# A change to a kernel

A Trainium2 kernel in raw Bass. Each change is traced through the code before it is run; then its result is given, and at the end why.

## The inputs

From the reference program:

~~~python
kernel_name = 'mk_conv_preact_d2_conv_nchw256_r2_3f93f1'
~~~

The reference program's inputs, by name, type and shape:

~~~text
x: float32 [2, 128, 32, 32]
L0_conv_Wq: float32 [8, 16, 16]
L0_conv_bq: float32 [8, 16]
L0_conv_Wk: float32 [8, 16, 16]
L0_conv_bk: float32 [8, 16]
L0_conv_Wv: float32 [8, 16, 16]
L0_conv_bv: float32 [8, 16]
L0_conv_Wp: float32 [8, 16, 16]
L0_conv_bp: float32 [8, 16]
L1_conv_conv_w: float32 [128, 1, 7, 7]
L1_conv_conv_b: float32 [128]
L1_conv_ln_g: float32 [128]
L1_conv_ln_b: float32 [128]
L1_conv_w1: float32 [128, 512]
L1_conv_b1: float32 [512]
L1_conv_w2: float32 [512, 128]
L1_conv_b2: float32 [128]
~~~

## The kernel

This version passes the check below. Parts that the changes do not touch are left out, as marked.

~~~python
from contextlib import ExitStack
import concourse.bass as bass
from concourse import mybir
F32 = mybir.dt.float32
BF16 = mybir.dt.bfloat16
ACT = mybir.ActivationFunctionType
ALU = mybir.AluOpType
AX = mybir.AxisListType
P = 128
B = 2
HEADS, D = 8, 16
SIDE = 32
N = SIDE * SIDE
T = B * HEADS
NT = N // P
HALF = N // 2
PARTS = 3
# ... lines 18 to 21 left out
SCALE = float(D) ** -0.5
VW = 32
PR = 4
KS = 7
PAD = KS // 2
WIDE = SIDE + 2 * PAD
PADDED = WIDE * WIDE
SHIFTS = 4
CG = P // SHIFTS
GROUPS = P // CG
SPAN = 2
# ... lines 33 to 41 stand in the diff
C_TAPS = C_MASK + CG
C_CONV = C_TAPS + TAPS
C_COLS = C_CONV + KS * KS
(V_BQ, V_BK, V_BP, V_CB, V_G, V_B, V_B2, V_B1) = range(C_COLS, C_COLS + 8)
C_END = V_B1 + FC
MIDDLE = T // 4 + 1
# ... lines 48 to 53 stand in the diff
        def sem(name):
            return ctx.enter_context(nc.semaphore(name))
        xs = sb("xs", [P, B, N])
        xn = sb("xn", [P, B, N])
        w = sb("w", [P, C_END])
        bv = sb("bv", [1, P])
# ... lines 60 to 62 left out
        ks = sb("ks", [P, T * N], BF16)
        va = sb("va", [P, T * NT * VW])
        pr = sb("pr", [P, PR, N])
# ... lines 66 to 73 left out
        ot = sb("ot", [P, NT, T * D])
        oc = sb("oc", [P, B, N])
        x1 = xs
        xpad = sb("xpad", [P, PADDED + SHIFTS])
        xr = sb("xr", [P, GROUPS, PADDED + SHIFTS])
# ... lines 79 to 86 stand in the diff
        warm = sb("warm", [P, HALF], BF16)
        b1s = sb("b1s", [P, FC])
        w1s = sb("w1s", [P, HID])
        w1g = sb("w1g", [P, HID])
        w2s = sb("w2s", [P, FC, P])
        ps = ctx.enter_context(nc.psum_tensor("ps", [P, 8, HALF], F32))
        sm = [ps[:, 2 * i:2 * i + 2, :].rearrange("p a n -> p (a n)") for i in range(2)]
        st = [ps[:, 4 + i, :] for i in range(2)]
        pv = ps[:, 6, :]
        mi = ps[:, 7, :]
# ... lines 97 to 99 left out
        acc = [spare[:, b * N:(b + 1) * N] for b in range(B)]
        acc_pool = spare[:, 2 * N:3 * N]
        product = spare[:, 3 * N:4 * N]
        y = [rest[:, b, :] for b in range(B)]
        whole = part[:, :, :, :].rearrange("p i n c -> p (i n c)").bitcast(F32)
        yc = [whole[:, b * N:(b + 1) * N] for b in range(B)]
# ... lines 106 to 117 stand in the diff
        ones = w[:, C_ONES:C_ONES + P]
        spreadm = ones
        def vec(c, n=1):
# ... lines 121 to 128 stand in the diff
            if full not in made:
                made[full] = sem(full)
            return made[full]
        s_ready = sem("s_ready")
        max_done = sem("max_done")
# ... lines 134 to 140 left out
        u_ready = sem("u_ready")
        ot_ready = sem("ot_ready")
        rd_ready = sem("rd_ready")
        ot_done = sem("ot_done")
        block = ctx.enter_context(nc.Block())
        def later(t, n):
# ... lines 147 to 154 stand in the diff
            nc.vector.bn_aggr(chan[:, :], stats[:, :]).then_inc(S("gn_chan"), 1)
            v.wait_ge(S("gn_mean"), n + 1)
            v.wait_ge(S("gn_chan"), n + 1)
            nc.vector.tensor_copy(mean[:, :], mi[:, 2 * n:2 * n + 1]).then_inc(S("gn_mean2"), 1)
            v.wait_ge(S("gn_mean2"), n + 1)
            nc.vector.tensor_tensor(dev[:, :], chan[:, 0:1], mean[:, :], ALU.subtract).then_inc(S("gn_dev"), 1)
            v.wait_ge(S("gn_dev"), n + 1)
            nc.vector.scalar_tensor_tensor(out=spread[:, :], in0=dev[:, :], scalar=dev[:, 0:1], in1=chan[:, 1:2],
                                           op0=ALU.mult, op1=ALU.add).then_inc(S("gn_spread"), 1)
# ... lines 164 to 173 stand in the diff
            nc.tensor.matmul(mi[:, 2 * n:2 * n + 1], group, chan[:, 0:1], start=True, stop=True).then_inc(S("gn_mean"), 1)
            t.wait_ge(S("gn_spread"), n + 1)
            nc.tensor.matmul(mi[:, 2 * n + 1:2 * n + 2], group, spread[:, :], start=True, stop=True)\
                .then_inc(S("gn_var"), 1)
        def gn_pool(g, n):
            ve, rs = gn_tiles[n][4:6]
            g.wait_ge(S("gn_ve"), n + 1)
            nc.gpsimd.tensor_tensor(rs[:, :], ve[:, :], power[:, 0:1], ALU.pow).then_inc(S("gn_rstd"), 1)
        @block.sync
        def _(sp):
# ... lines 184 to 189 left out
            def fetch_stack(b, lo, hi, done):
                for n in range(PARTS):
                    for i, (order, dst) in enumerate(((Q_ORDER, qs), (K_ORDER, ks))):
                        sp.wait_ge(S(f"sent{i}{n}", b), 16)
                        for g in range(STACK // D):
                            if order[g] == n:
                                sp.dma_start(
                                    dst[g * D:(g + 1) * D, (b * HEADS + lo) * N:(b * HEADS + hi) * N]
                                    .rearrange("d (h n) -> d h n", n=N),
                                    parts_dram[i, b, n, lo:hi].rearrange("h d n -> d h n")).then_inc(done, 16)
            sp.dma_start(xs[:, 0, :], x[0]).then_inc(S("x", 0), 16)
            sp.dma_start(w[:, :], wpack).then_inc(S("w"), 16)
            sp.dma_start(xs[:, 1, :], x[1]).then_inc(S("x", 1), 16)
            sp.dma_start(bv[:, :], bvrow).then_inc(S("bv"), 16)
            sp.dma_start(ks[STACK:ROWS, :], ones3).then_inc(S("kones"), 16)
            send_parts(0)
            fetch_stack(0, 0, 2, S("stack_first"))
            fetch_stack(0, 2, HEADS, S("stack", 0))
            sp.dma_start(w1s[:, :], w1).then_inc(S("w12"), 16)
            sp.dma_start(w2s[:, :, :], w2.rearrange("(f p) c -> p f c", p=P)).then_inc(S("w12"), 16)
            def row_max(s, r):
# ... lines 211 to 235 stand in the diff
            nc.gpsimd.memset(zeros[:, :], 0.0).then_inc(S("power"), 1)
            nc.gpsimd.memset(warm[:, :], 0.0).then_inc(S("warm"), 1)
# ... lines 238 to 240 left out
            g.wait_ge(S("power"), 2)
            g.wait_ge(S("w"), 16)
            nc.gpsimd.tensor_copy(idb[:, :], ident).then_inc(S("idb"), 1)
            for b in range(B):
                gn_pool(g, b)
            nc.gpsimd.memset(xpad[:, :], 0.0).then_inc(S("xpad0"), 1)
# ... lines 247 to 250 left out
            def split_max(s, r):
                if later(s, 2):
                    g.wait_ge(mt_ready, s - 1)
                g.wait_ge(max_done, NT * s + NT)
                hi, mid, lo = (mparts[:, r, n * NT:(n + 1) * NT] for n in range(PARTS))
                nc.gpsimd.tensor_tensor(hi, zeros[:, :], mx[:, r, :], ALU.subtract).then_inc(m_step, 1)
                g.wait_ge(m_step, 5 * s + 1)
                nc.gpsimd.tensor_tensor(mres[:, r, :], mx[:, r, :], hi, ALU.add).then_inc(m_step, 1)
                g.wait_ge(m_step, 5 * s + 2)
                nc.gpsimd.tensor_tensor(mid, zeros[:, :], mres[:, r, :], ALU.subtract).then_inc(m_step, 1)
                g.wait_ge(m_step, 5 * s + 3)
                nc.gpsimd.tensor_tensor(mlast[:, r, :], mres[:, r, :], mid, ALU.add).then_inc(m_step, 1)
                g.wait_ge(m_step, 5 * s + 4)
# ... lines 264 to 302 stand in the diff
            nc.scalar.activation(loaded[:, :], zeros[:, 0:1], ACT.Exp).then_inc(S("loaded"), 1)
            a.wait_ge(S("w"), 16)
            a.wait_ge(S("va0"), 2)
            for b in range(B):
                for i in range(2):
# ... lines 308 to 310 left out
                    nc.scalar.activation(part[:, i, 0, :], sm[i], ACT.Identity, bias=vec(V_BQ + i)).then_inc(S(f"part{i}0", b), 1)
                a.wait_ge(S("projv", b), 1)
                for c in range(2):
                    for j in range(4):
                        last = nc.scalar.activation(
# ... lines 316 to 318 left out
                last.then_inc(S("va", b), 1)
            def copy_max(s, r):
# ... lines 321 to 323 left out
                nc.scalar.activation(mrows[:, r, :], mt, ACT.Copy).then_inc(mt_done, 1)
            def copy_u(t, r):
                a.wait_ge(pv_done, NT * t + NT)
# ... lines 327 to 334 stand in the diff
                            a.wait_ge(pv_done, NT * t + (j - PR + 1))
                        nc.scalar.activation(pr[:, j % PR, c * HALF:(c + 1) * HALF], st[c], ACT.Exp,
                                             scale=SCALE).then_inc(exp_done, 1)
                    if j == 0 and later(t, 1):
                        copy_u(t - 1, 1 - r)
                    if j == 3 and not last:
                        copy_max(t + 1, 1 - r)
            def finish(b):
                a.wait_ge(S("ot_T", b), 1)
                nc.scalar.activation(oc[:, b, :], sm[0], ACT.Copy).then_inc(S("oc", b), 1)
            copy_max(0, 0)
            head(0, 0)
            head(1, 1)
            with a.Fori(1, MIDDLE) as pair:
                head(2 * pair, 0)
                head(2 * pair + 1, 1)
# ... lines 351 to 371 stand in the diff
                for i in range(2):
                    v.wait_ge(S(f"proj{i}", b), 1)
                    v.wait_ge(S(f"part{i}0", b), 1)
                    nc.vector.scalar_tensor_tensor(out=rest[:, i, :], in0=sm[i], scalar=vec(V_BQ + i),
                                                   in1=part[:, i, 0, :], op0=ALU.add, op1=ALU.subtract)\
                        .then_inc(S(f"rest{i}", b), 1)
            def split_parts(b):
# ... lines 379 to 383 left out
                for i in range(2):
                    v.wait_ge(S(f"part{i}1", b), 1)
                    if b:
                        v.wait_ge(S(f"sent{i}2", b - 1), 16)
# ... lines 388 to 397 stand in the diff
                if i == 0 and later(s, 2):
                    v.wait_ge(m_step, 5 * s - 5)
                nc.vector.tensor_reduce(mx[:, r, i:i + 1], sm[i % 2], AX.X, ALU.max).then_inc(max_done, 1)
            def normalise(t, r):
                v.wait_ge(ot_ready, t + 1)
                nc.vector.reciprocal(rden[:, r, :, :], otp[:, :, :, D]).then_inc(rd_ready, 1)
                v.wait_ge(rd_ready, t + 1)
                nc.vector.tensor_tensor(
                    ot[:, :, bass.ds(t * D, D)].rearrange("p (q k) d -> p q k d", k=2),
                    otp[:, :, :, 0:D],
                    rden[:, r, :, :].rearrange("p q (k a) -> p q k a", a=1).broadcast_to([P, 4, 2, D]), ALU.mult).then_inc(ot_done, 1)
            def head(t, r, ahead=True):
                for i in range(NT):
                    if ahead:
                        maxima(t + 2, r, i)
                    if i == 5 and later(t, 1):
                        normalise(t - 1, 1 - r)
            def finish(b):
                v.wait_ge(S("projp", b), 1)
                nc.vector.scalar_tensor_tensor(out=x1[:, b, :], in0=sm[1], scalar=vec(V_BP), in1=xs[:, b, :],
# ... lines 418 to 452 stand in the diff
                maxima(1, 1, i)
            split_parts(1)
            head(0, 0)
            head(1, 1)
            with v.Fori(1, MIDDLE) as pair:
                head(2 * pair, 0)
                head(2 * pair + 1, 1)
            finish(0)
            for t in range(2 * MIDDLE, 2 * MIDDLE + 2):
                head(t, t % 2)
# ... lines 463 to 511 stand in the diff
                t_.wait_ge(S("xn", b), 1)
# ... lines 513 to 517 left out
                for i in range(2):
                    for c in range(2):
                        last = nc.tensor.matmul(sm[i][:, c * HALF:(c + 1) * HALF], vec(C_WQ + i * P, P),
                                                xn[:, b, c * HALF:(c + 1) * HALF], start=True, stop=True)
                    last.then_inc(S(f"proj{i}", b), 1)
                t_.wait_ge(S("bv"), 16)
                for j in range(NT):
                    o = st[j // 4][:, (j % 4) * P:(j % 4 + 1) * P]
                    nc.tensor.matmul(o, xn[:, b, j * P:(j + 1) * P], vec(C_WV, P), start=True, stop=False)
                    last = nc.tensor.matmul(o, ones[0:1, :], bv[:, :], start=False, stop=True)
# ... lines 528 to 539 left out
            def scores(s, i):
                if not (isinstance(s, int) and NT * s + i < 2):
                    t_.wait_ge(max_done, NT * s + (i - 1))
                for c in range(2):
                    last = nc.tensor.matmul(sm[i % 2][:, c * HALF:(c + 1) * HALF],
# ... lines 545 to 554 left out
            def turn_u(t, r):
                t_.wait_ge(u_ready, t + 1)
                t_.wait_ge(mt_done, T if isinstance(t, int) and t >= T - 2 else t + 3)
                if later(t, 1):
                    t_.wait_ge(ot_done, t)
                for i in range(2):
                    last = nc.tensor.transpose(mi[:, OT_AT + i * P:OT_AT + (i + 1) * P],
                                               u[:, r, i * P:(i + 1) * P], ident)
                last.then_inc(ot_ready, 1)
# ... lines 564 to 570 left out
            def times_v(t, r, j):
                if j == 0:
                    if later(t, 1):
                        t_.wait_ge(u_ready, t)
                t_.wait_ge(exp_done, 2 * NT * t + (2 * j + 2))
                for q in range(4):
                    last = nc.tensor.matmul(pv[q * VW:(q + 1) * VW, 0:2 * P], va[:, (t * NT + j) * VW:(t * NT + j + 1) * VW],
# ... lines 578 to 584 stand in the diff
                    scores_t(t, j)
                    if j:
                        times_v(t, r, j - 1)
                    if j == 2 and not last:
                        turn_max(t + 1, 1 - r)
                    if j == 5 and later(t, 1):
# ... lines 591 to 596 stand in the diff
                t_.wait_ge(max_done, NT * T if b else NT * (2 * MIDDLE + 2))
                for i in range(NT):
                    last = nc.tensor.transpose(
                        sm[0][:, i * P:(i + 1) * P],
                        ot[:, i, b * P:(b + 1) * P], ident)
                last.then_inc(S("ot_T", b), 1)
                t_.wait_ge(S("oc", b), 1)
                for c in range(2):
                    last = nc.tensor.matmul(sm[1][:, c * HALF:(c + 1) * HALF], vec(C_WP, P),
                                            oc[:, b, c * HALF:(c + 1) * HALF], start=True, stop=True)
                last.then_inc(S("projp", b), 1)
# ... lines 608 to 626 left out
            finish(0)
            t_.wait_ge(S("x1", 0), 1)
            for t in range(2 * MIDDLE, 2 * MIDDLE + 2):
                head(t, t % 2)
            gn_pe(t_, B)
# ... lines 632 to 727 stand in the diff
    import concourse.bacc as bacc
# ... lines 729 to 738 left out
    centre = (eye - np.full((P, P), 1.0 / P, f32)).astype(f32)
# ... lines 740 to 769 left out
~~~

## The check

Each version is built for the chip and then run in the instruction-level simulator with its race detector on. The run must end, and the outputs must be finite and agree with the reference within bounds. A version can fail by a data race, a semaphore race, a deadlock, NaN or inf, wrong values, a read of memory that it has not written, or a refusal by the build. The simulator fills memory that was never written with NaN and refuses most reads of bytes that still belong to an earlier tile. The race detector takes semaphore waits and drains, with what follows from them, as order. Queue order serves between TensorE's matmuls and transposes, except in the row-tile case below; on another engine it does not order a compute instruction's write after an earlier compute instruction's read, whatever the distance. It also counts as data races, when nothing orders them, two engines on one PSUM bank and 32-partition quadrant, reads included; two matmuls from different row tiles of one tiling mode into one bank and quadrant; and two Pool instructions in which different Q7 cores both read or both write the same 16 partitions, the cores being counted from each operand's start partition. A wait on an engine's compute instruction covers its earlier compute instructions. Most reads of SBUF or PSUM bytes last written under another tensor's name are refused, padding included.

## Change 1, to the kernel above

~~~diff
--- before.py
+++ after.py
@@ -33,9 +33,11 @@
 TAPS = GROUPS * KS * SPAN
 HID = 4 * P
 FC = HID // P
-PE_ROWS = (4, 3)
-DVE_ROWS = (2, 3)
-POOL_ROWS = (1, 1)
+PE_ROWS = (4, 4)
+DVE_TAPS = (13, 14)
+POOL_TAPS = tuple(KS * KS - KS * PE_ROWS[b] - DVE_TAPS[b] for b in range(B))
+PIECES = ((0, 0, N), (1, 0, HALF), (1, HALF, N))
+TOP = SIDE // 2 + PAD
 GN_EPS = 1e-5
 LN_EPS = 1e-6
 (C_WQ, C_WK, C_WV, C_WP, C_ID, C_CENTRE, C_GROUP, C_MEAN, C_ONES, C_MASK) = range(0, 10 * P, P)
@@ -48,6 +50,7 @@
 OT_AT = 128
 def build(nc, x, wpack, bvrow, ones3, w1, w2, out):
     parts_dram = nc.dram_tensor("parts_dram", (2, B, PARTS, HEADS, D, N), BF16, kind="Internal").ap()
+    pad_dram = nc.dram_tensor("pad_dram", (B, P, PADDED + SHIFTS), F32, kind="Internal").ap()
     with ExitStack() as ctx:
         def sb(name, shape, dt=F32):
             return ctx.enter_context(nc.sbuf_tensor(name, shape, dt))
@@ -79,8 +82,8 @@
         wt = sb("wt", [P, TAPS, CG])
         gn_tiles = [[sb(f"gn{k}_{n}", [P, m]) for n, m in (("stats", 12), ("chan", 2), ("dev", 1), ("spread", 1), ("vareps", 1), ("rstd", 1), ("mean", 1))]
                     for k in range(2 * B)]
-        vareps = sb("vareps", [P, B, NT])
-        rstd = sb("rstd", [P, B, NT])
+        vareps = sb("vareps", [P, len(PIECES), NT])
+        rstd = sb("rstd", [P, len(PIECES), NT])
         zeros = sb("zeros", [P, NT])
         power = sb("power", [P, NT])
         loaded = sb("loaded", [P, 1])
@@ -106,12 +109,18 @@
         sq = y
         yn = xn
         diag = whole[:, B * N:(B + 1) * N]
-        hid = pr
+        hid = [ks[:, 0:HEADS * N].bitcast(F32).rearrange("p (f n) -> p f n", f=FC), pr]
         fin = [oc[:, b, :] for b in range(B)]
         lower = ps[:, 4:6, :].rearrange("p a n -> p (a n)")
-        conv_out = [sm[0], lower]
-        scale_out = [sm[0], lower]
+        conv_out = sm[0]
+        centred = sm[1]
         mlp_out = lower
+        def var_out(k):
+            return sm[0][:, 0:NT] if k == 0 else pv[:, NT * k:NT * k + tiles(k)]
+        def scale_out(k):
+            return sm[1] if k == 0 else mi
+        def tiles(k):
+            return (PIECES[k][2] - PIECES[k][1]) // P
         ident = w[:, C_ID:C_ID + P]
         centre = w[:, C_CENTRE:C_CENTRE + P]
         group = w[:, C_GROUP:C_GROUP + P]
@@ -121,8 +130,13 @@
             return w[:, c:c + n]
         def image(tile):
             return tile.rearrange("p (a c) -> p a c", c=SIDE)
-        def window(dy, dx):
-            return xpad[:, 0:PADDED].rearrange("p (a c) -> p a c", c=WIDE)[:, dy:dy + SIDE, dx:dx + SIDE]
+        def window(k, tap):
+            _, lo, hi = PIECES[k]
+            dy, dx = tap // KS, tap % KS
+            return xpad[:, 0:PADDED].rearrange("p (a c) -> p a c", c=WIDE)[
+                :, lo // SIDE + dy:hi // SIDE + dy, dx:dx + SIDE]
+        def weight(tap):
+            return w[:, C_CONV + tap:C_CONV + tap + 1]
         made = {}
         def S(name, b=None):
             full = name if b is None else f"{name}_{b}"
@@ -147,8 +161,8 @@
             return not isinstance(t, int) or t >= n
         def gn_dve(v, n, source, arrived, dest, done):
             stats, chan, dev, spread, ve, rs, mean = gn_tiles[n]
-            v.wait_ge(*arrived)
             for c in range(2):
+                v.wait_ge(*arrived(c))
                 nc.vector.bn_stats(stats[:, 6 * c:6 * c + 6],
                                    source[:, c * HALF:(c + 1) * HALF]).then_inc(S("gn_stats"), 1)
             v.wait_ge(S("gn_stats"), 2 * n + 2)
@@ -164,10 +178,14 @@
             v.wait_ge(S("gn_var"), n + 1)
             nc.vector.tensor_scalar(ve[:, :], mi[:, 2 * n + 1:2 * n + 2], GN_EPS, None, ALU.add).then_inc(S("gn_ve"), 1)
             v.wait_ge(S("gn_rstd"), n + 1)
-            if len(dest.shape) == 3:
-                source = source.rearrange("p (a c) -> p a c", c=SIDE)
-            nc.vector.tensor_scalar(dest, source, mean[:, 0:1], rs[:, 0:1],
-                                    ALU.subtract, ALU.mult).then_inc(done, 1)
+            if len(dest.shape) == 2:
+                nc.vector.tensor_scalar(dest, source, mean[:, 0:1], rs[:, 0:1],
+                                        ALU.subtract, ALU.mult).then_inc(done, 1)
+            else:
+                for c in range(2):
+                    rows = slice(c * SIDE // 2, (c + 1) * SIDE // 2)
+                    nc.vector.tensor_scalar(dest[:, rows, :], image(source)[:, rows, :], mean[:, 0:1], rs[:, 0:1],
+                                            ALU.subtract, ALU.mult).then_inc(done, 1)
         def gn_pe(t, n):
             _, chan, _, spread, _, _, _ = gn_tiles[n]
             t.wait_ge(S("gn_chan"), n + 1)
@@ -211,25 +229,38 @@
                 sp.wait_ge(mt_done, s + 1)
                 sp.dma_start(qs[STACK:ROWS, bass.ds(s * N, N)].rearrange("r (i p) -> r i p", p=P),
                              mrows[:, r, :]).then_inc(s_mrow[r], 16)
+            def replicate(b):
+                ends = (0, TOP * WIDE, (SIDE + PE_ROWS[b] - 1) * WIDE)
+                for h in range(2):
+                    lo, hi = ends[h], ends[h + 1]
+                    sp.wait_ge(S("xpad", b), h + 1)
+                    sp.dma_start(pad_dram[b, :, lo + h * SHIFTS:hi + SHIFTS],
+                                 xpad[:, lo + h * SHIFTS:hi + SHIFTS]).then_inc(S(f"pad_sent{h}", b), 16)
+                for h in range(2):
+                    lo, hi = ends[h], ends[h + 1]
+                    sp.wait_ge(S(f"pad_sent{h}", b), 16)
+                    if b:
+                        sp.wait_ge(S("conv0", b - 1), 1)
+                        sp.wait_ge(S("conv1", b - 1), 1)
+                    for s in range(SHIFTS):
+                        sp.dma_start(xr[s * CG:(s + 1) * CG, :, lo:hi],
+                                     pad_dram[b, :, lo + s:hi + s].rearrange("(g c) n -> c g n", c=CG))\
+                            .then_inc(S(f"rep{h}", b), 16)
             row_max(0, 0)
             row_max(1, 1)
             send_parts(1)
             fetch_stack(1, 0, HEADS, S("stack", 1))
-            with sp.Fori(1, T // 2) as pair:
+            with sp.Fori(1, T // 2 - 1) as pair:
                 row_max(2 * pair, 0)
                 row_max(2 * pair + 1, 1)
-            for b in range(B):
-                sp.wait_ge(S("xpad", b), 1)
-                if b:
-                    sp.wait_ge(S("conv", b - 1), 1)
-                for g in range(GROUPS):
-                    for s in range(SHIFTS):
-                        sp.dma_start(xr[s * CG:(s + 1) * CG, g, 0:PADDED],
-                                     xpad[g * CG:(g + 1) * CG, s:s + PADDED]).then_inc(S("rep", b), 16)
-            for b in range(B):
-                sp.wait_ge(S("fin", b), 1)
-                sp.dma_start(out[b], fin[b]).then_inc(S("out"), 16)
-            sp.wait_ge(S("out"), 16 * B)
+            replicate(0)
+            for s in range(T - 2, T):
+                row_max(s, s % 2)
+            replicate(1)
+            for k, (b, lo, hi) in enumerate(PIECES):
+                sp.wait_ge(S("fin", k), 1)
+                sp.dma_start(out[b][:, lo:hi], fin[b][:, lo:hi]).then_inc(S("out"), 16)
+            sp.wait_ge(S("out"), 16 * len(PIECES))
         @block.gpsimd
         def _(g):
             nc.gpsimd.memset(power[:, :], -0.5).then_inc(S("power"), 1)
@@ -264,39 +295,47 @@
                 nc.gpsimd.tensor_tensor(lo, zeros[:, :], mlast[:, r, :], ALU.subtract).then_inc(m_step, 1)
             split_max(0, 0)
             split_max(1, 1)
-            made_taps = []
-            def conv_taps(b, n):
-                first = KS - POOL_ROWS[b]
-                for k in range(len(made_taps), min(len(made_taps) + n, POOL_ROWS[b] * KS)):
-                    dy, dx = first + k // KS, k % KS
-                    weight = w[:, C_CONV + dy * KS + dx:C_CONV + dy * KS + dx + 1]
+            def conv_taps(lo, hi):
+                for k in range(lo, min(hi, POOL_TAPS[0])):
+                    tap = KS * PE_ROWS[0] + DVE_TAPS[0] + k
                     if k == 0:
-                        g.wait_ge(S("xpad", b), 1)
-                        if b:
-                            g.wait_ge(S("acc", b - 1), 1)
-                        nc.gpsimd.tensor_scalar(image(acc_pool), window(dy, dx), weight, 0.0, ALU.mult, ALU.add)\
-                            .then_inc(S("pool_tap", b), 1)
+                        g.wait_ge(S("xpad", 0), 2)
+                        nc.gpsimd.tensor_scalar(image(acc_pool), window(0, tap), weight(tap), 0.0, ALU.mult, ALU.add)\
+                            .then_inc(S("pool_tap", 0), 1)
                     else:
-                        g.wait_ge(S("pool_tap", b), k)
-                        nc.gpsimd.tensor_scalar(image(product), window(dy, dx), weight, 0.0, ALU.mult, ALU.add)\
-                            .then_inc(S("pool_product", b), 1)
-                        g.wait_ge(S("pool_product", b), k)
-                        nc.gpsimd.tensor_tensor(acc_pool, acc_pool, product, ALU.add).then_inc(S("pool_tap", b), 1)
-                    made_taps.append(k)
+                        g.wait_ge(S("pool_tap", 0), k)
+                        nc.gpsimd.tensor_scalar(image(product), window(0, tap), weight(tap), 0.0, ALU.mult, ALU.add)\
+                            .then_inc(S("pool_product"), 1)
+                        g.wait_ge(S("pool_product"), k)
+                        nc.gpsimd.tensor_tensor(acc_pool, acc_pool, product, ALU.add).then_inc(S("pool_tap", 0), 1)
+            def add_products(h, lo, hi):
+                for k in range(max(lo, 1), min(hi, POOL_TAPS[1])):
+                    m = (POOL_TAPS[1] - 1) * h + k - 1
+                    g.wait_ge(S("act_product"), POOL_TAPS[1] * h + k + 1)
+                    if m:
+                        g.wait_ge(S("pool_tap", 1), m)
+                    half = acc_pool[:, h * HALF:(h + 1) * HALF]
+                    nc.gpsimd.tensor_tensor(half, half, product[:, m % 2 * HALF:(m % 2 + 1) * HALF], ALU.add)\
+                        .then_inc(S("pool_tap", 1), 1)
+            def ln_pow(k):
+                g.wait_ge(S("ln_ve", k), 1)
+                nc.gpsimd.tensor_tensor(rstd[:, k, 0:tiles(k)], vareps[:, k, 0:tiles(k)], power[:, 0:tiles(k)],
+                                        ALU.pow).then_inc(S("ln_rstd", k), 1)
             with g.Fori(1, MIDDLE + 2) as pair:
                 split_max(2 * pair, 0)
                 split_max(2 * pair + 1, 1)
             gn_pool(g, B)
             for s in (T - 2, T - 1):
                 split_max(s, s % 2)
-                conv_taps(0, 2)
-            conv_taps(0, KS * KS)
+                conv_taps(2 * (s - T + 2), 2 * (s - T + 3))
+            conv_taps(4, POOL_TAPS[0])
+            ln_pow(0)
             gn_pool(g, B + 1)
-            made_taps.clear()
-            conv_taps(1, KS * KS)
-            for b in range(B):
-                g.wait_ge(S("ln_ve", b), 1)
-                nc.gpsimd.tensor_tensor(rstd[:, b, :], vareps[:, b, :], power[:, :], ALU.pow).then_inc(S("ln_rstd", b), 1)
+            add_products(0, 0, POOL_TAPS[1])
+            add_products(1, 0, 4)
+            ln_pow(1)
+            add_products(1, 4, POOL_TAPS[1])
+            ln_pow(2)
         @block.scalar
         def _(a):
             a.wait_ge(S("power"), 2)
@@ -327,8 +366,10 @@
                 if later(t, 2):
                     a.wait_ge(ot_ready, t - 1)
                 nc.scalar.activation(u[:, r, :], pv[:, 0:2 * P], ACT.Copy).then_inc(u_ready, 1)
-            def head(t, r, last=False):
+            def head(t, r, last=False, middle=None):
                 for j in range(NT):
+                    if j == 4 and middle:
+                        middle()
                     for c in range(2):
                         a.wait_ge(st_ready, 2 * NT * t + (2 * j + c + 1))
                         if c == 0 and not (isinstance(t, int) and NT * t + j < PR):
@@ -351,21 +392,45 @@
             finish(0)
             for t in range(2 * MIDDLE, T - 2):
                 head(t, t % 2)
+            def ln_square(k):
+                b, lo, hi = PIECES[k]
+                a.wait_ge(S("centred", k), 1)
+                nc.scalar.activation(sq[b][:, lo:hi], centred[:, lo:hi], ACT.Square).then_inc(S("sq", k), 1)
+                nc.scalar.activation(yc[b][:, lo:hi], centred[:, lo:hi], ACT.Copy).then_inc(S("yc", k), 1)
+            def gelus(k):
+                b, lo, hi = PIECES[k]
+                for f in range(FC):
+                    a.wait_ge(S("hid"), FC * k + f + 1)
+                    a.wait_ge(S("b1"), 1)
+                    nc.scalar.activation(hid[b][:, f, lo:hi], sm[f % 2][:, lo:hi], ACT.Gelu,
+                                         bias=b1s[:, f:f + 1]).then_inc(S("gelu"), 1)
+            def products(h, lo, hi):
+                for k in range(lo, min(hi, POOL_TAPS[1])):
+                    tap = KS * PE_ROWS[1] + DVE_TAPS[1] + k
+                    a.wait_ge(S("xpad", 1), 2)
+                    a.wait_ge(S("acc", 0), 1)
+                    if k == 0:
+                        dest = acc_pool[:, h * HALF:(h + 1) * HALF]
+                    else:
+                        m = (POOL_TAPS[1] - 1) * h + k - 1
+                        if m >= 2:
+                            a.wait_ge(S("pool_tap", 1), m - 1)
+                        dest = product[:, m % 2 * HALF:(m % 2 + 1) * HALF]
+                    nc.scalar.activation(image(dest), window(1 + h, tap), ACT.Copy, scale=weight(tap))\
+                        .then_inc(S("act_product"), 1)
             head(T - 2, 0)
-            head(T - 1, 1, last=True)
+            head(T - 1, 1, last=True, middle=lambda: ln_square(0))
             copy_u(T - 1, 1)
-            finish(1)
-            for b in range(B):
-                a.wait_ge(S("centred", b), 1)
-                nc.scalar.activation(sq[b], sm[1], ACT.Square).then_inc(S("sq", b), 1)
-                nc.scalar.activation(yc[b], sm[1], ACT.Copy).then_inc(S("yc", b), 1)
-            for b in range(B):
-                for f in range(FC):
-                    a.wait_ge(S("hid"), FC * b + f + 1)
-                    if b:
-                        a.wait_ge(S("mlp", 0), 1)
-                    a.wait_ge(S("b1"), 1)
-                    nc.scalar.activation(hid[:, f, :], sm[f % 2], ACT.Gelu, bias=b1s[:, f:f + 1]).then_inc(S("gelu"), 1)
+            a.wait_ge(S("ot_T", 1), 1)
+            nc.scalar.activation(oc[:, 1, 0:HALF], lower[:, 0:HALF], ACT.Copy).then_inc(S("oc", 1), 1)
+            gelus(0)
+            products(0, 0, POOL_TAPS[1])
+            products(1, 0, 4)
+            ln_square(1)
+            products(1, 4, POOL_TAPS[1])
+            gelus(1)
+            ln_square(2)
+            gelus(2)
         @block.vector
         def _(v):
             def split_rest(b):
@@ -388,10 +453,10 @@
                     nc.vector.tensor_tensor(part[:, i, 2, :], rest[:, i, :], part[:, i, 1, :], ALU.subtract)\
                         .then_inc(S(f"part{i}2", b), 1)
             v.wait_ge(S("w"), 16)
-            gn_dve(v, 0, xs[:, 0, :], (S("x", 0), 16), xn[:, 0, :], S("xn", 0))
+            gn_dve(v, 0, xs[:, 0, :], lambda c: (S("x", 0), 16), xn[:, 0, :], S("xn", 0))
             split_rest(0)
             split_parts(0)
-            gn_dve(v, 1, xs[:, 1, :], (S("x", 1), 16), xn[:, 1, :], S("xn", 1))
+            gn_dve(v, 1, xs[:, 1, :], lambda c: (S("x", 1), 16), xn[:, 1, :], S("xn", 1))
             split_rest(1)
             def maxima(s, r, i):
                 v.wait_ge(s_ready, NT * s + (i + 1))
@@ -418,35 +483,63 @@
                                                op0=ALU.add, op1=ALU.add).then_inc(S("x1", b), 1)
             def norm_mid(b):
                 if b:
-                    v.wait_ge(S("rep", b - 1), 16 * GROUPS * SHIFTS)
-                    v.wait_ge(S("pool_tap", b - 1), POOL_ROWS[b - 1] * KS)
+                    for h in range(2):
+                        v.wait_ge(S(f"pad_sent{h}", b - 1), 16)
+                    v.wait_ge(S("pool_tap", b - 1), POOL_TAPS[b - 1])
                 v.wait_ge(S("xpad0"), 1)
                 inner = xpad[:, 0:PADDED].rearrange("p (a c) -> p a c", c=WIDE)[:, PAD:PAD + SIDE, PAD:PAD + SIDE]
-                gn_dve(v, B + b, x1[:, b, :], (S("x1", b), 1), inner, S("xpad", b))
-            made_taps = []
-            def conv_taps(b, n):
-                for k in range(len(made_taps), min(len(made_taps) + n, DVE_ROWS[b] * KS)):
-                    dy, dx = PE_ROWS[b] + k // KS, k % KS
-                    weight = w[:, C_CONV + dy * KS + dx:C_CONV + dy * KS + dx + 1]
-                    if k == 0:
-                        v.wait_ge(S("xpad", b), 1)
+                gn_dve(v, B + b, x1[:, b, :], lambda c: (S("x1", b), c + 1 if b else 1), inner, S("xpad", b))
+            def conv_taps(k, lo, hi=None):
+                b, first, end = PIECES[k]
+                before = DVE_TAPS[b] * (k - b)
+                sums = image(acc[b][:, first:end])
+                for n in range(lo, DVE_TAPS[b] if hi is None else min(hi, DVE_TAPS[b])):
+                    tap = KS * PE_ROWS[b] + n
+                    if n == 0:
+                        v.wait_ge(S("xpad", b), 2)
                         if b == 0:
                             v.wait_ge(st_ready, 2 * NT * (HEADS + 1))
-                        nc.vector.tensor_scalar(image(acc[b]), window(dy, dx), weight, vec(V_CB), ALU.mult, ALU.add)\
+                        nc.vector.tensor_scalar(sums, window(k, tap), weight(tap), vec(V_CB), ALU.mult, ALU.add)\
                             .then_inc(S("dve_tap", b), 1)
                     else:
-                        v.wait_ge(S("dve_tap", b), k)
-                        nc.vector.scalar_tensor_tensor(out=image(acc[b]), in0=window(dy, dx), scalar=weight,
-                                                       in1=image(acc[b]), op0=ALU.mult, op1=ALU.add)\
-                            .then_inc(S("dve_tap", b), 1)
-                    made_taps.append(k)
-            def conv_sum(b):
-                v.wait_ge(S("dve_tap", b), DVE_ROWS[b] * KS)
-                v.wait_ge(S("pool_tap", b), POOL_ROWS[b] * KS)
-                nc.vector.tensor_tensor(acc[b], acc[b], acc_pool, ALU.add).then_inc(S("acc", b), 1)
-                v.wait_ge(S("acc", b), 1)
-                v.wait_ge(S("conv", b), 1)
-                nc.vector.tensor_tensor(y[b], conv_out[b], acc[b], ALU.add).then_inc(S("y", b), 1)
+                        v.wait_ge(S("dve_tap", b), before + n)
+                        nc.vector.scalar_tensor_tensor(out=sums, in0=window(k, tap), scalar=weight(tap), in1=sums,
+                                                       op0=ALU.mult, op1=ALU.add).then_inc(S("dve_tap", b), 1)
+            def conv_sum(k):
+                b, lo, hi = PIECES[k]
+                v.wait_ge(S("dve_tap", b), DVE_TAPS[b] * (k - b + 1))
+                v.wait_ge(S("pool_tap", b), (POOL_TAPS[b] - b) * (k - b + 1))
+                nc.vector.tensor_tensor(acc[b][:, lo:hi], acc[b][:, lo:hi], acc_pool[:, lo:hi], ALU.add)\
+                    .then_inc(S("acc", k), 1)
+                v.wait_ge(S("acc", k), 1)
+                v.wait_ge(S(f"conv{lo // HALF}", b), 1)
+                v.wait_ge(S(f"conv{hi // HALF - 1}", b), 1)
+                nc.vector.tensor_tensor(y[b][:, lo:hi], conv_out[:, lo:hi], acc[b][:, lo:hi], ALU.add)\
+                    .then_inc(S("y", k), 1)
+            def ln_root(k):
+                v.wait_ge(S("ln_var", k), 1)
+                nc.vector.tensor_scalar(vareps[:, k, 0:tiles(k)], var_out(k), LN_EPS, None, ALU.add)\
+                    .then_inc(S("ln_ve", k), 1)
+            def ln_diag(k):
+                v.wait_ge(S("ln_rstd", k), 1)
+                if k:
+                    v.wait_ge(S("scale", k - 1), 1)
+                nc.vector.tensor_tensor(
+                    diag[:, 0:tiles(k) * P].rearrange("p (i c) -> p i c", c=P),
+                    ident.rearrange("p (a c) -> p a c", a=1).broadcast_to([P, tiles(k), P]),
+                    rstd[:, k, 0:tiles(k)].rearrange("p (i a) -> p i a", a=1).broadcast_to([P, tiles(k), P]), ALU.mult)\
+                    .then_inc(S("diag", k), 1)
+            def ln_apply(k):
+                b, lo, hi = PIECES[k]
+                v.wait_ge(S("scale", k), 1)
+                v.wait_ge(S("yc", k), 1)
+                nc.vector.tensor_tensor(yn[:, b, lo:hi], yc[b][:, lo:hi], scale_out(k)[:, 0:hi - lo], ALU.mult)\
+                    .then_inc(S("yn", k), 1)
+            def output(k):
+                b, lo, hi = PIECES[k]
+                v.wait_ge(S("mlp", k), 1)
+                nc.vector.scalar_tensor_tensor(out=fin[b][:, lo:hi], in0=mlp_out[:, lo:hi], scalar=vec(V_B2),
+                                               in1=x1[:, b, lo:hi], op0=ALU.add, op1=ALU.add).then_inc(S("fin", k), 1)
             for i in range(NT):
                 maxima(0, 0, i)
             for i in range(NT):
@@ -463,49 +556,44 @@
             norm_mid(0)
             for t in range(2 * MIDDLE + 2, T - 2):
                 head(t, t % 2)
-            conv_taps(0, KS)
-            head(T - 2, 0, ahead=False)
-            conv_taps(0, KS)
-            head(T - 1, 1, ahead=False)
-            conv_taps(0, KS * KS)
-            normalise(T - 1, 1)
             v.wait_ge(S("w12"), 32)
             nc.vector.tensor_scalar(w1g[:, :], w1s[:, :], vec(V_G), None, ALU.mult).then_inc(S("w1g"), 1)
+            conv_taps(0, 0, 3)
             v.wait_ge(S("lnb"), 1)
-            nc.vector.tensor_tensor(b1s[:, :], pv[:, 0:FC], vec(V_B1, FC), ALU.add).then_inc(S("b1"), 1)
-            def ln_root(b):
-                v.wait_ge(S("ln_var", b), 1)
-                nc.vector.tensor_scalar(vareps[:, b, :], pv[:, 32 + NT * b:32 + NT * b + NT], LN_EPS, None, ALU.add)\
-                    .then_inc(S("ln_ve", b), 1)
-                v.wait_ge(S("ln_ve", b), 1)
-                v.wait_ge(S("ln_rstd", b), 1)
-                if b:
-                    v.wait_ge(S("scale", b - 1), 1)
-                nc.vector.tensor_tensor(
-                    diag.rearrange("p (i c) -> p i c", c=P),
-                    ident.rearrange("p (a c) -> p a c", a=1).broadcast_to([P, NT, P]),
-                    rstd[:, b, :].rearrange("p (i a) -> p i a", a=1).broadcast_to([P, NT, P]), ALU.mult)\
-                    .then_inc(S("diag", b), 1)
-            def ln_apply(b):
-                v.wait_ge(S("scale", b), 1)
-                v.wait_ge(S("yc", b), 1)
-                nc.vector.tensor_tensor(yn[:, b, :], yc[b], scale_out[b], ALU.mult).then_inc(S("yn", b), 1)
-            made_taps.clear()
-            finish(1)
+            nc.vector.tensor_tensor(b1s[:, :], sm[1][:, 0:FC], vec(V_B1, FC), ALU.add).then_inc(S("b1"), 1)
+            conv_taps(0, 3, 8)
+            normalise(T - 3, 1)
+            conv_taps(0, 8)
+            conv_sum(0)
+            ln_root(0)
+            ln_diag(0)
+            normalise(T - 2, 0)
+            ln_apply(0)
+            normalise(T - 1, 1)
+            v.wait_ge(S("ot_T", 1), 2)
+            nc.vector.tensor_copy(oc[:, 1, HALF:N], lower[:, HALF:N]).then_inc(S("oc_low"), 1)
+            for c in range(2):
+                v.wait_ge(S("projp", 1), c + 1)
+                cols = slice(c * HALF, (c + 1) * HALF)
+                nc.vector.scalar_tensor_tensor(out=x1[:, 1, cols], in0=lower[:, cols], scalar=vec(V_BP),
+                                               in1=xs[:, 1, cols], op0=ALU.add, op1=ALU.add).then_inc(S("x1", 1), 1)
             norm_mid(1)
-            conv_sum(0)
-            conv_taps(1, 7)
-            ln_root(0)
-            conv_taps(1, 4)
-            ln_apply(0)
-            conv_taps(1, KS * KS)
+            conv_taps(1, 0)
+            output(0)
             conv_sum(1)
+            conv_taps(2, 0, 5)
             ln_root(1)
+            conv_taps(2, 5, 6)
+            ln_diag(1)
+            conv_taps(2, 6, 8)
             ln_apply(1)
-            for b in range(B):
-                v.wait_ge(S("mlp", b), 1)
-                nc.vector.scalar_tensor_tensor(out=fin[b], in0=mlp_out, scalar=vec(V_B2), in1=x1[:, b, :],
-                                               op0=ALU.add, op1=ALU.add).then_inc(S("fin", b), 1)
+            conv_taps(2, 8)
+            conv_sum(2)
+            ln_root(2)
+            ln_diag(2)
+            ln_apply(2)
+            output(1)
+            output(2)
         @block.tensor
         def _(t_):
             def project(b):
@@ -578,7 +666,7 @@
                                             pr[:, j % PR, 2 * P * q:2 * P * (q + 1)],
                                             start=(j == 0), stop=(j == NT - 1))
                 last.then_inc(pv_done, 1)
-            def head(t, r, ahead=True, last=False):
+            def head(t, r, ahead=True, last=False, also=()):
                 for j in range(NT):
                     if j == 0:
                         t_.wait_ge(s_mrow[r], (t - r) * 8 + 16)
@@ -591,6 +679,9 @@
                         turn_u(t - 1, 1 - r)
                     if ahead:
                         scores(t + 2, j)
+                    for step, function, *given in also:
+                        if step == j:
+                            function(*given)
                 times_v(t, r, NT - 1)
             def finish(b):
                 t_.wait_ge(ot_done, HEADS * (b + 1))
@@ -632,96 +723,128 @@
             t_.wait_ge(S("gn_ve"), B + 1)
             for t in range(2 * MIDDLE + 2, T - 2):
                 head(t, t % 2)
-            head(T - 2, 0, ahead=False)
-            head(T - 1, 1, ahead=False, last=True)
-            turn_u(T - 1, 1)
-            def conv(b, half):
-                for m in range(PE_ROWS[b] * SPAN):
+            def conv(b, half, lo, hi):
+                if lo == 0:
+                    t_.wait_ge(S(f"rep{half}", b), 16 * SHIFTS)
+                for m in range(lo, hi):
                     dy, e = m // SPAN, m % SPAN
                     at = (dy + half * SIDE // 2) * WIDE + e * SHIFTS
                     for g in range(GROUPS):
                         rows = xr[:, g, at:at + SIDE // 2 * WIDE].rearrange("p (a c) -> p a c", c=WIDE)
-                        last = nc.tensor.matmul(conv_out[b][g * CG:(g + 1) * CG, half * HALF:(half + 1) * HALF],
+                        last = nc.tensor.matmul(conv_out[g * CG:(g + 1) * CG, half * HALF:(half + 1) * HALF],
                                                 wt[:, g * KS * SPAN + m, :], rows[:, :, 0:SIDE],
                                                 start=(m == 0), stop=(m == PE_ROWS[b] * SPAN - 1))
-                if half:
-                    last.then_inc(S("conv", b), 1)
-            def centre_out(b):
-                t_.wait_ge(S("y", b), 1)
-                if b:
-                    t_.wait_ge(S("yc", b - 1), 1)
-                for c in range(2):
-                    last = nc.tensor.matmul(sm[1][:, c * HALF:(c + 1) * HALF], centre, y[b][:, c * HALF:(c + 1) * HALF],
-                                            start=True, stop=True)
-                last.then_inc(S("centred", b), 1)
-            def ln_var(b):
-                t_.wait_ge(S("sq", b), 1)
-                t_.wait_ge(S("ln_ve", b - 1) if b else S("b1"), 1)
-                for i in range(NT):
-                    last = nc.tensor.matmul(pv[:, 32 + NT * b + i:32 + NT * b + i + 1], sq[b][:, i * P:(i + 1) * P],
+                if hi == PE_ROWS[b] * SPAN:
+                    last.then_inc(S(f"conv{half}", b), 1)
+            def first_bias():
+                t_.wait_ge(S("w12"), 32)
+                t_.wait_ge(S("wt"), 1)
+                t_.wait_ge(max_done, NT * T)
+                for f in range(FC):
+                    last = nc.tensor.matmul(sm[1][:, f:f + 1], w1s[:, f * P:(f + 1) * P], vec(V_B), start=True, stop=True)
+                last.then_inc(S("lnb"), 1)
+            def banks(k):
+                _, lo, hi = PIECES[k]
+                return [slice(c, c + HALF) for c in range(lo, hi, HALF)]
+            def centre_out(k):
+                b = PIECES[k][0]
+                t_.wait_ge(S("y", k), 1)
+                t_.wait_ge(S("b1"), 1)
+                for cols in banks(k):
+                    last = nc.tensor.matmul(centred[:, cols], centre, y[b][:, cols], start=True, stop=True)
+                last.then_inc(S("centred", k), 1)
+            def ln_var(k):
+                b, lo, _ = PIECES[k]
+                t_.wait_ge(S("sq", k), 1)
+                if k == 2:
+                    t_.wait_ge(S("ln_ve", 1), 1)
+                for i in range(tiles(k)):
+                    last = nc.tensor.matmul(var_out(k)[:, i:i + 1], sq[b][:, lo + i * P:lo + (i + 1) * P],
                                             vec(C_MEAN), start=True, stop=True)
-                last.then_inc(S("ln_var", b), 1)
-            def ln_scale(b):
-                t_.wait_ge(S("diag", b), 1)
-                for c in range(2):
-                    last = nc.tensor.matmul(scale_out[b][:, c * HALF:(c + 1) * HALF], spreadm,
+                last.then_inc(S("ln_var", k), 1)
+            def ln_scale(k):
+                t_.wait_ge(S("diag", k), 1)
+                t_.wait_ge(S("yn", 1) if k == 2 else S("yc", k), 1)
+                for c in range(len(banks(k))):
+                    last = nc.tensor.matmul(scale_out(k)[:, c * HALF:(c + 1) * HALF], ones,
                                             diag[:, c * HALF:(c + 1) * HALF], start=True, stop=True)
-                last.then_inc(S("scale", b), 1)
-            def mlp(b, f):
+                last.then_inc(S("scale", k), 1)
+            def mlp(k, f, c=None):
+                b = PIECES[k][0]
                 if f == 0:
-                    t_.wait_ge(S("yn", b), 1)
+                    t_.wait_ge(S("yn", k), 1)
                     t_.wait_ge(S("w1g"), 1)
-                if b or f >= 2:
-                    t_.wait_ge(S("gelu"), FC * b + f - 1)
-                elif f == 1:
-                    t_.wait_ge(S("yc", 1), 1)
-                for c in range(2):
-                    last = nc.tensor.matmul(sm[f % 2][:, c * HALF:(c + 1) * HALF], w1g[:, f * P:(f + 1) * P],
-                                            yn[:, b, c * HALF:(c + 1) * HALF], start=True, stop=True)
-                last.then_inc(S("hid"), 1)
-            def mlp_down(b, f):
-                t_.wait_ge(S("gelu"), FC * b + f + 1)
+                elif f >= 2:
+                    t_.wait_ge(S("gelu"), FC * k + f - 1)
+                for n, cols in enumerate(banks(k)):
+                    if c is None or c == n:
+                        last = nc.tensor.matmul(sm[f % 2][:, cols], w1g[:, f * P:(f + 1) * P],
+                                                yn[:, b, cols], start=True, stop=True)
+                if c != 0:
+                    last.then_inc(S("hid"), 1)
+            def mlp_down(k, f):
+                b = PIECES[k][0]
+                t_.wait_ge(S("gelu"), FC * k + f + 1)
                 if f == 0:
-                    t_.wait_ge(S("fin", 0) if b else S("yn", 1), 1)
-                for c in range(2):
-                    last = nc.tensor.matmul(mlp_out[:, c * HALF:(c + 1) * HALF], w2s[:, f, :],
-                                            hid[:, f, c * HALF:(c + 1) * HALF], start=(f == 0), stop=(f == FC - 1),
-                                            skip_group_check=True)
+                    if k:
+                        t_.wait_ge(S("fin", 0), 1)
+                    else:
+                        t_.wait_ge(S("x1", 1), 2)
+                for cols in banks(k):
+                    last = nc.tensor.matmul(mlp_out[:, cols], w2s[:, f, :], hid[b][:, f, cols],
+                                            start=(f == 0), stop=(f == FC - 1), skip_group_check=True)
                 if f == FC - 1:
-                    last.then_inc(S("mlp", b), 1)
-            t_.wait_ge(S("w12"), 32)
-            t_.wait_ge(u_ready, T)
-            for f in range(FC):
-                last = nc.tensor.matmul(pv[:, f:f + 1], w1s[:, f * P:(f + 1) * P], vec(V_B), start=True, stop=True)
-            last.then_inc(S("lnb"), 1)
-            finish(1)
-            t_.wait_ge(S("wt"), 1)
-            t_.wait_ge(S("rep", 0), 16 * GROUPS * SHIFTS)
-            conv(0, 0)
+                    last.then_inc(S("mlp", k), 1)
+            units = PE_ROWS[0] * SPAN
+            head(T - 2, 0, ahead=False,
+                 also=[(0, first_bias)] + [(n * 7 // units + 1, conv, 0, 0, n, n + 1) for n in range(units)])
+            head(T - 1, 1, ahead=False, last=True,
+                 also=[(n * 2 // units, conv, 0, 1, n, n + 1) for n in range(units)]
+                 + [(3, centre_out, 0), (5, ln_var, 0), (7, ln_scale, 0)])
+            mlp(0, 0, 0)
+            turn_u(T - 1, 1)
+            mlp(0, 0, 1)
+            t_.wait_ge(ot_done, T)
+            for i in range(NT):
+                last = nc.tensor.transpose(lower[:, i * P:(i + 1) * P], ot[:, i, P:2 * P], ident)
+                if i % (NT // 2) == NT // 2 - 1:
+                    last.then_inc(S("ot_T", 1), 1)
+            mlp(0, 1, 0)
+            for c, done in enumerate((S("oc", 1), S("oc_low"))):
+                t_.wait_ge(done, 1)
+                nc.tensor.matmul(lower[:, c * HALF:(c + 1) * HALF], vec(C_WP, P), oc[:, 1, c * HALF:(c + 1) * HALF],
+                                 start=True, stop=True).then_inc(S("projp", 1), 1)
+            mlp(0, 1, 1)
+            mlp(0, 2)
             gn_pe(t_, B + 1)
-            conv(0, 1)
-            centre_out(0)
-            ln_var(0)
-            t_.wait_ge(S("rep", 1), 16 * GROUPS * SHIFTS)
-            conv(1, 0)
-            ln_scale(0)
-            conv(1, 1)
-            centre_out(1)
-            mlp(0, 0)
-            ln_var(1)
-            mlp(0, 1)
-            mlp(0, 2)
-            ln_scale(1)
             mlp(0, 3)
             for f in range(FC):
                 mlp_down(0, f)
+            units = PE_ROWS[1] * SPAN
+            conv(1, 0, 0, units)
+            conv(1, 1, 0, units // 2)
+            centre_out(1)
+            conv(1, 1, units // 2, units - 1)
+            ln_var(1)
+            conv(1, 1, units - 1, units)
+            ln_scale(1)
             mlp(1, 0)
             mlp(1, 1)
+            centre_out(2)
+            mlp(1, 2)
+            ln_var(2)
+            mlp(1, 3)
+            mlp_down(1, 0)
+            ln_scale(2)
+            for f in range(1, FC):
+                mlp_down(1, f)
+            mlp(2, 0)
+            mlp(2, 1)
             for f in range(2, FC):
-                mlp(1, f)
-                mlp_down(1, f - 2)
+                mlp(2, f)
+                mlp_down(2, f - 2)
             for f in range(2, FC):
-                mlp_down(1, f)
+                mlp_down(2, f)
     return nc
 def kernel(**inputs):
     import numpy as np
~~~

### Trace

1. Inventory, in diff order.
   - Constants: `PE_ROWS=(4,4)`, `DVE_TAPS=(13,14)`, so `POOL_TAPS=(8,7)`. `PIECES` is (0,0,1024), (1,0,512), (1,512,1024). `TOP=16+3=19`.
   - `pad_dram` is new, B x 128 x (PADDED+4). `vareps` and `rstd` now have 3 rows.
   - `hid[0]` moves into `ks`. `conv_out` is banks 0-1, `centred` banks 2-3, `mlp_out` banks 4-5, and the later `var_out` and `scale_out` use banks 6 and 7.
   - `gn_dve` writes a 3-D dest in two halves, with one `done` increment each.
   - SP: `replicate(b)` goes xpad -> `pad_dram` -> `xr`, using `pad_sent{h}` and `rep{h}`. It is placed around `row_max(14)` and `row_max(15)`.
   - Pool: new tap loop, `add_products`, `ln_pow`.
   - ACT: `ln_square`, `gelus`, `products`, and a hook at j==4.
   - DVE: taps by piece, a split `x1` for batch 1, reordered norms.
   - PE: conv, LN and MLP steps are woven into heads 14 and 15, and the rest is pieced.

2. Sizes. PADDED is 38*38=1444. `ks[:, 0:8*1024]` in bf16 bitcasts to 4096 fp32, which is 4 x 1024, so `hid[0]` fits. The line defining `spare` is left out, so which tensor it aliases cannot be seen.

3. Does PE conv for batch 0 enter banks 0-1 while maxima are still being read? `first_bias` at step 0 of head 14 does `t_.wait_ge(max_done, NT * T)`, i.e. 128. Conv begins at step 1, so all reductions are over. `first_bias` itself writes bank 2, and `centre_out` waits for `S("b1")` before overwriting it. Both banks are closed by waits.

4. Can heads 14 and 15 deadlock?
   - PE head 15 step 3 waits `y_0`. DVE needs `acc_0`, `conv0_0` and `conv1_0`. The latter is issued in steps 0-1 of head 15 (8 units over 2 steps).
   - DVE first does `normalise(13)`, which needs `ot_ready` 14, from head 14 step 5.
   - Pool needs `max_done` and then `xpad_0`>=2, both early.
   - ACT at j==4 waits `centred_0`, issued at PE step 3. `ln_var` at step 5 waits `sq_0`, from that hook. `ln_scale` at step 7 waits `diag_0`, reached by DVE after Pool's `ln_pow(0)`.
   - `turn_u(15)` needs `ot_done` 15, from `normalise(14)`, which stands before `ln_apply(0)`.
   
   No cycle appears.

5. Banks at the join. `ln_var(0)` writes `sm[0][:, 0:8]` after `sq_0`. That increment follows `centred_0`, which follows `y_0`, so DVE's read of `conv_out` is finished. `mlp(0,0,0)` writes bank 0 after `yn_0`, and DVE's `vareps` read is earlier than that. Transposes into `lower` wait `ot_done` 16, after the last exps. PE's projection into bank 4 waits `oc_1`, and into bank 5 `oc_low`. Nothing overlaps here.

6. The staged copy of xpad. Take `ends` with `PE_ROWS`=4: (0, 19*38=722, 35*38=1330).
   - DMA h=0 reads `xpad[:, 0:726]`, elements 0..725, after `sp.wait_ge(S("xpad", b), 1)`.
   - DMA h=1 reads `xpad[:, 726:1334]` after xpad>=2.
   
   Which elements does each half of the norm write? `inner` starts at row 3, column 3. Half c=0 is image rows 0..15, padded rows 3..18. Half c=1 is padded rows 19..34, columns 3..34. Its first element is 19*38+3=725. DMA h=0 therefore reads an element written only by the second half, while waiting for the first half alone. Elements 722..724 are padding columns and harmless; 725 is not.

7. Is this ordered some other way for b=0? Before `replicate(0)` SP runs `row_max(13)`, with `sp.wait_ge(mt_done, s + 1)`, i.e. 14.
   - ACT gives that at j==3 of head 12, after waiting `st_ready` for `scores_t(12,3)`.
   - PE issues that after `scores(14,2)`, which waits `max_done` >= 8*14+1=113.
   - The increment to 113 is DVE's `maxima(14,0)` in head 12, placed after `norm_mid(0)`.
   
   A wait on a DVE instruction covers its earlier ones, so both halves of xpad are written by then. For b=0 the short wait is rescued by this chain.

8. Is it rescued for b=1? Before `replicate(1)` SP has only `row_max(15)` and the batch 0 transfers, plus a wait for `xpad_1`>=1. Those row steps belong to head 14's time, long before `norm_mid(1)`. The first DVE half increments `xpad_1` to 1 and SP may issue the DMA at once. DVE's second `tensor_scalar` has no wait after the first: both sit in `for c in range(2)` with only `.then_inc(done, 1)`. Neither side waits for the other. The waits in `norm_mid(1)` on `pad_sent{h}` concern batch 0 only. So the read of element 725 on every partition and the DVE write of it are unordered.

9. Does the element matter? `rep1` takes `pad_dram[b, :, 722+s:...]`, so 725 is used, and h=1's transfer starts at 726. Its only source is h=0's copy, so a stale batch 0 value could also reach conv. The race comes first, at the access itself.

10. Remaining places, briefly. Reuse of xpad by DVE for batch 1 waits both `pad_sent` and `pool_tap_0`=8, and DVE's own 13 taps were waited in `conv_sum(0)`. `xr` reuse waits `conv0_0` and `conv1_0`. The `products` ring waits `pool_tap_1` at m-1 before slot m%2 is rewritten. ACT's seven per half match `POOL_TAPS[1]*h+k+1`, and Pool's six adds per half match `(POOL_TAPS[b]-b)*(k-b+1)` = 6 and 12.

11. Weighing. No earlier stop was found in heads 14-15. The unordered pair at xpad element 725 for batch 1 stands on every schedule, since no wait joins the DMA and the second half. Wrong values would be secondary. The forecast is a data race between SP's h=0 `pad_sent` DMA and DVE's second normalising write.

Verdict before the run: it fails with a data race (chance of passing: 4 in 100).

### Result

The version failed with a data race.

~~~text
RaceCondition: Single-core race (core 0)
READ(xpad) without proper synchronization with prior op WRITE(xpad) which is DVE instruction #230, but this READ is only synchronized with DVE instructions through #229. The current op is SDMA packets on HWDGE queue of SP (qSPDynamicHW) engines 0,1,2,3,4,5,6,7,8,9,10,11,12,13,14,15 (#81 on engine 0).
Prior Instruction I-1572 : DVE TensorScalarPtr out=[dt.float32@xpad_set+725:[[1448, 128], [38, 16], [1, 32]]] in=[dt.float32@xs_set+1536:[[2048, 128], [1, 512]], dt.float32@gn3_mean_set:[[1, 128], [1, 1]], dt.float32@gn3_rstd_set:[[1, 128], [1, 1]]] op0=AluOpType.subtract reverse0=False op1=AluOpType.mult reverse1=False apply_transpose=False is_tensor_scalar_addr=False is_scalar_tensor_tensor=False is_tensor_tensor_scan=False negate_second_output=False  update:S[xpad_1]++1
Current Instruction I-193 :  SP DMACopy wait:S[xpad_1]>=1 out=[dt.float32@pad_dram_set+185344:[[1448, 128], [1, 726]]] in=[dt.float32@xpad_set:[[1448, 128], [1, 726]]] queue=qSPDynamicHW mode=Copy oob_is_err=True cce_op=AluOpType.bypass single_packet=False ant_dge_precooked=True  update:S[pad_sent0_1]+=16
~~~

## Trying a fix

Step 6 of the trace found it: DMA h=0 reads xpad[:, 0:726] after S[xpad_1]>=1, and I-1572, DVE #230, writes from +725. The replicas take at most 722+3 elements from that copy, so both staging ranges should meet at 725.

~~~diff
--- before.py
+++ after.py
@@ -235,6 +235,6 @@
                     lo, hi = ends[h], ends[h + 1]
                     sp.wait_ge(S("xpad", b), h + 1)
-                    sp.dma_start(pad_dram[b, :, lo + h * SHIFTS:hi + SHIFTS],
-                                 xpad[:, lo + h * SHIFTS:hi + SHIFTS]).then_inc(S(f"pad_sent{h}", b), 16)
+                    sp.dma_start(pad_dram[b, :, lo + h * (SHIFTS - 1):hi + SHIFTS - 1],
+                                 xpad[:, lo + h * (SHIFTS - 1):hi + SHIFTS - 1]).then_inc(S(f"pad_sent{h}", b), 16)
                 for h in range(2):
                     lo, hi = ends[h], ends[h + 1]
~~~

The first transfer now covers 0..724 and the second 725..1332. Elements 722..724 are zero padding that neither normalising write touches. The largest replica indices are 724 for h=0 and 1332 for h=1, so no gap appears, and both pad_sent waits precede the h=1 replicas. Counts are unchanged. The remaining risk is a fault in the later pieces that this race hid, including the tensor behind the left-out spare line. Chance of passing: 83 in 100.

The patched version deadlocked.

~~~text
DeadlockException: Deadlock detected!
simulate(): machine quiescent with 7 timeline(s) still parked — deadlock:
  Core 0: ACT waits for PE, PE waits for ACT.
  The program has branches, so an instruction said to be still to come may never run.
  Core 0: ACT is stuck at I-1112 (EventSemaphore, just before kernel.py:405): hid (Sem197) is 7 and must be >= 8. PE I-3706 (Matmult, kernel.py:781) would add 1, but comes 5 instructions after I-3700, where PE is stuck; 4 more instructions would add to it.
  Core 0: PE is stuck at I-3700 (EventSemaphore, just before kernel.py:762): sq_2 (Sem205) is 0 and must be >= 1. ACT I-1115 (Activation, kernel.py:398) would add 1, but comes 2 instructions after I-1112, where ACT is stuck.
[cut]
~~~

### A second try, on top of the first

The first fault is gone; an order fault that it hid now shows. In gelus(1), f=3 asks S("hid") for FC*1+3+1=8, at ACT I-1112. Batch 0 gave four increments and mlp(1,0) to mlp(1,2) three, hence 7. The eighth is mlp(1,3), whose last matmul is PE I-3706, but PE first stops at ln_var(2), I-3700, for sq_2. ACT gives sq_2 at I-1115 in ln_square(2), which stands after gelus(1). The change's final PE sequence closes this cycle. A repair has to let mlp(1,3) precede that wait. Its own wait is gelu>=6, already reachable, and it covers the earlier read of bank 2. Swapping the two PE lines leaves ACT's order and all counts alone. The same check on pieces 0 and 1 finds no such cycle: their sq does not stand behind a gelu that still lacks its hid.

~~~diff
--- before.py
+++ after.py
@@ -833,6 +833,6 @@
             centre_out(2)
             mlp(1, 2)
+            mlp(1, 3)
             ln_var(2)
-            mlp(1, 3)
             mlp_down(1, 0)
             ln_scale(2)
~~~

ACT gets hid 8, ends gelus(1), squares piece 2 from centred_2 and releases ln_var(2). DVE and Pool then supply diag_2, so ln_scale(2) and the rest of mlp_down(1) follow. The moved matmuls write bank 2, while centred piece 2 stays in bank 3 until yc_2 has been taken. No count changes. The tail after this point has not run yet, so a late race or a wrong value is the remaining risk. Chance of passing: 88 in 100.

The patched version passed the check.

The run confirms both repairs together; nothing was run on a chip. The first hunk alone moved the run past the race to the deadlock, and the swap was not tried without it. The second try's "A repair has to let mlp(1,3) precede that wait" is too strong: ACT could instead run `ln_square(2)` before the f=3 step of `gelus(1)`, since `centre_out(2)` already stands ahead of `mlp(1, 2)`. The patch cures both faults: the early h=0 copy keeps its overlap with the second half. Only the place of `ln_var(2)` ahead of `mlp(1, 3)` is given up, and no wait is added. No other printed place shows either slip.

## Why change 1 failed

The rule that decides the race is the checker's, stated under "The check": semaphore waits and drains, with what follows from them, order two engines. Before the change `gn_dve` wrote the padded image in one `tensor_scalar`, so a wait for one increment of `xpad` covered all of it.

The second fault is a plain wait cycle: each engine runs its instructions in order, so one that must supply a count must not stand behind a wait that needs this count. Before the change ACT squared both batches before its first Gelu, and PE issued each `ln_var` with that square already ahead of the Gelus. The pieced order put `ln_square(2)` after all of `gelus(1)` while PE kept `ln_var(2)` ahead of `mlp(1, 3)`. No timing avoids that stop.

A chip can be harmed by the race too. Element 725 is a real pixel, the h=1 replicas read it from `pad_dram`, and h=1's copy started at 726. A stale value would therefore reach the convolution. The Trainium skill's overview calls unsynchronised concurrent access to the same memory a real hazard. How often the DMA would read first was not run.

The trace in hindsight. The forecast was right. Steps 6 and 8 decided it: element 725, and no wait joining the copy to the second half. Step 7's chain for batch 0 recounts correctly (113, head 12), and the message names only batch 1.

Step 8 is false in "only `row_max(15)`": `for s in range(T - 2, T)` puts `row_max(14)` between the two `replicate` calls as well. Its "head 14's time" holds for row 15 alone, since `copy_max(t + 1, 1 - r)` puts row 14 in head 13. This does not touch the race.

The trace's deadlock search stopped at head 15 and so missed the cycle over `hid` and `sq_2` in the tail, which the first try's run brought to light. The patched version opens it on PE's side.

Step 2 left `spare` open, since its line is left out; the result does not settle it.

To carry over. When a whole-buffer handoff is split into halves with one semaphore count each, compute the first and last flat element that each copy reads, overlap margin included, against the first element that the later half writes. Then follow the waits through the tail as well: a count must not be issued behind a wait that needs it.
